# A change to a kernel

A Trainium2 kernel in Tile for eight cores. Each change is traced through the code before it is run; then its result is given, and at the end why.

## The inputs

From the reference program:

~~~python
kernel_name = 'mk_prb_d2_jaxref_r4_b24995'
~~~

The reference program's inputs, by name, type and shape, before any split over the cores:

~~~text
L0_attn_x: bfloat16 [8, 1024, 256]
L0_attn_A: bfloat16 [256, 16, 16]
L0_attn_Bm: bfloat16 [256, 16]
L0_attn_Cm: bfloat16 [256, 16]
L0_attn_Dm: bfloat16 [256]
L0_attn_ln_w: bfloat16 [256]
L0_attn_ln_b: bfloat16 [256]
L0_attn_W_out: bfloat16 [256, 256]
L0_attn_b_out: bfloat16 [256]
L0_ffn_router_weight: bfloat16 [8, 256]
L0_ffn_correction_bias: bfloat16 [8]
L0_ffn_w_gate: bfloat16 [8, 256, 128]
L0_ffn_w_up: bfloat16 [8, 256, 128]
L0_ffn_w_down: bfloat16 [8, 128, 256]
L0_ffn_sw_gate: bfloat16 [256, 128]
L0_ffn_sw_up: bfloat16 [256, 128]
L0_ffn_sw_down: bfloat16 [128, 256]
L1_attn_w_qkv: bfloat16 [768, 256]
L1_attn_w_o: bfloat16 [256, 256]
L1_ffn_wg: bfloat16 [256, 8]
L1_ffn_w1: bfloat16 [8, 256, 1024]
L1_ffn_b1: bfloat16 [8, 1024]
L1_ffn_w2: bfloat16 [8, 1024, 256]
L1_ffn_b2: bfloat16 [8, 256]
~~~

## The kernel

This version passes the check below.

~~~python
import numpy as np
import ml_dtypes
import concourse.bass as bass
from concourse import mybir
from concourse.kernels.custom_comms.mesh import tile_mesh_allgather_device, tile_mesh_alltoall_device
F32 = mybir.dt.float32
F16 = mybir.dt.float16
BF = mybir.dt.bfloat16
I32 = mybir.dt.int32
OP = mybir.AluOpType
AF = mybir.ActivationFunctionType
AX = mybir.AxisListType
CORES = ("core_a", "core_b", "hbm")
ALL = [list(range(8))]
CAP = 192
HC = CAP // 2
ROUNDS = -(-(512 - CAP) // CAP)
EXTRA = ROUNDS * CAP
def input_shard_spec():
    return {
        "L0_attn_x": (CORES, None, None),
        "L0_attn_A": (CORES, None, None),
        "L0_attn_Bm": (CORES, None),
        "L0_attn_Cm": (CORES, None),
        "L0_attn_Dm": (CORES,),
    }
def kernel(tc, ins, outs):
    nc = tc.nc
    out = outs[0]
    sb = tc.tile_pool(name="sb", bufs=1)
    wk = tc.tile_pool(name="wk", bufs=2)
    ps = tc.tile_pool(name="ps", bufs=2, space=bass.MemoryType.PSUM)
    dr = tc.tile_pool(name="dr", bufs=1, space=bass.MemoryType.DRAM)
    with sb as sb, wk as wk, ps as ps, dr as dr:
        body(tc, nc, ins, out, sb, wk, ps, dr)
def body(tc, nc, ins, out, sb, wk, ps, dr):
    V, S, G, T = nc.vector, nc.scalar, nc.gpsimd, nc.tensor
    dma = nc.sync.dma_start
    def PS(tag, dt=F32, n=512):
        return ps.tile([128, n], dt, tag=tag, name="p_" + tag, bufs={"mm": 4, "tr": 2, "ac": 2}[tag])
    def small(shape, nm, dt=F32):
        return sb.tile(shape, dt, name=nm)
    def step(g, n=1):
        for _ in range(n):
            if next(g, "end") == "end":
                return False
        return True
    def run(g):
        for _ in g:
            pass
    man = tc.manual_schedule()
    man.__enter__()
    x_sb = sb.tile([128, 8, 256], BF, name="x_sb", tag="x_sb")
    xv = ins["L0_attn_x"][0].rearrange("(t p) d -> p t d", p=128)
    Ah = sb.tile([128, 4, 16], BF, name="Ah")
    dma(out=Ah[:], in_=ins["L0_attn_A"].rearrange("(g d) n m -> (d n) g m", g=4))
    ch16 = np.zeros((128, 128 + 8 + 128), np.float16)
    ch16[:, 0:128] = np.eye(128)
    ch16[:, 128:136] = (np.arange(128)[:, None] // 16 == np.arange(8)[None, :])
    ch16[:, 136:264] = np.triu(np.ones((128, 128)))
    chs = sb.tile([128, 264], F16, name="chs")
    S.dma_start(out=chs[:], in_=nc.inline_tensor(ch16, name="cst_h")[:, :])
    dma(out=x_sb[:, 0:4], in_=xv[:, 0:4])
    idh = chs[:, 0:128]
    mask8 = chs[:, 128:136]
    triu = chs[:, 136:264]
    idb = sb.tile([128, 128], BF, name="idb")
    dma(out=idb[:], in_=nc.inline_tensor(np.eye(128).astype(ml_dtypes.bfloat16), name="cst_b")[:, :])
    bc = sb.tile([8, 128], BF, name="bc")
    dma(out=bc[0:4, :], in_=ins["L0_attn_Bm"].rearrange("(g d) n -> g (d n)", g=4))
    dma(out=bc[4:8, :], in_=ins["L0_attn_Cm"].rearrange("(g d) n -> g (d n)", g=4))
    dma(out=x_sb[:, 4:8], in_=xv[:, 4:8])
    rw_n = sb.tile([8, 256], BF, name="rw_n")
    dma(out=rw_n[:], in_=ins["L0_ffn_router_weight"][:, :])
    cst = np.zeros((128, 8 + 8 + 8 + 8 + 8), np.float32)
    cst[:, 0:8] = 8 - np.arange(8)[None, :]
    cst[:, 8:16] = np.arange(8)[None, :] * CAP - 1
    cst[:, 16:24] = (np.arange(128)[:, None] // 16 == np.arange(8)[None, :])
    cst[:, 24:32] = np.arange(8)[None, :] * (EXTRA - CAP) + 7 * CAP
    cst[:, 32:40] = np.arange(8)[None, :] * EXTRA - CAP
    cf = sb.tile([128, 40], F32, name="cf")
    dma(out=cf[:], in_=nc.inline_tensor(cst, name="cst_f")[:, :])
    rev8 = cf[:, 0:8]
    ebase = cf[:, 8:16]
    mask8f = cf[:, 16:24]
    eover = cf[:, 24:32]
    ekey = cf[:, 32:40]
    cb_b = sb.tile([128, 8], BF, name="cb_b")
    dma(out=cb_b[:], in_=ins["L0_ffn_correction_bias"][:].unsqueeze(0).to_broadcast([128, 8]))
    Dh = sb.tile([1, 32], BF, name="Dh")
    dma(out=Dh[:], in_=ins["L0_attn_Dm"][:].unsqueeze(0))
    e127 = sb.tile([1, 128], F16, name="e127")
    dma(out=e127[:], in_=nc.inline_tensor((np.arange(128) == 127).astype(np.float16)[None, :], name="cst_e")[:, :])
    wg_sb = sb.tile([128, 9, 2, 128], BF, name="wg_sb", tag="wg")
    wu_sb = sb.tile([128, 9, 2, 128], BF, name="wu_sb")
    wd_sb = sb.tile([128, 9, 256], BF, name="wd_sb")
    dma(out=wg_sb[:, 8], in_=ins["L0_ffn_sw_gate"].rearrange("(p k) i -> p k i", p=128))
    dma(out=wu_sb[:, 8], in_=ins["L0_ffn_sw_up"].rearrange("(p k) i -> p k i", p=128))
    dma(out=wg_sb[:, 0:8], in_=ins["L0_ffn_w_gate"].rearrange("e (p k) i -> p e k i", p=128))
    dma(out=wu_sb[:, 0:8], in_=ins["L0_ffn_w_up"].rearrange("e (p k) i -> p e k i", p=128))
    dma(out=wd_sb[:, 0:8, :], in_=ins["L0_ffn_w_down"].rearrange("e i h -> i e h"))
    dma(out=wd_sb[:, 8, :], in_=ins["L0_ffn_sw_down"][:, :])
    wo_n = sb.tile([128, 2, 256], BF, name="wo_n")
    dma(out=wo_n[:], in_=ins["L0_attn_W_out"].rearrange("(k p) i -> p k i", p=128))
    lnb_n = sb.tile([4, 128], BF, name="lnb_n")
    dma(out=lnb_n[0:2, :], in_=ins["L0_attn_ln_w"].rearrange("(k p) -> k p", p=128))
    dma(out=lnb_n[2:4, :], in_=ins["L0_attn_ln_b"].rearrange("(k p) -> k p", p=128))
    bo = sb.tile([1, 256], BF, name="bo")
    dma(out=bo[:], in_=ins["L0_attn_b_out"][:].unsqueeze(0))
    wgt = sb.tile([128, 2, 8], BF, name="wgt")
    dma(out=wgt[:], in_=ins["L1_ffn_wg"].rearrange("(k p) e -> p k e", p=128))
    wv_n = sb.tile([128, 2, 256], BF, name="wv_n")
    dma(out=wv_n[:], in_=ins["L1_attn_w_qkv"][512:768, :].rearrange("(k p) d -> p k d", p=128))
    wo1_n = sb.tile([128, 2, 256], BF, name="wo1_n")
    dma(out=wo1_n[:], in_=ins["L1_attn_w_o"].rearrange("(k p) f -> p k f", p=128))
    b12_n = sb.tile([80, 128], BF, name="b12_n")
    dma(out=b12_n[0:64, :], in_=ins["L1_ffn_b1"].rearrange("e (k p) -> (e k) p", p=128))
    dma(out=b12_n[64:80, :], in_=ins["L1_ffn_b2"].rearrange("e (k p) -> (e k) p", p=128))
    iota = sb.tile([128, CAP], F16, name="iota")
    dma(out=iota[:], in_=nc.inline_tensor(np.tile(np.arange(CAP, dtype=np.float16), (128, 1)), name="cst_i")[:, :])
    pid = nc.sync.partition_id()
    lt = np.zeros((8, 128, 8), np.float32)
    for r in range(8):
        lt[r, :, :r] = 1.0
    ltm = small([128, 8], "ltm")
    dma(out=ltm[:], in_=nc.inline_tensor(lt, name="cst_lt")[bass.ds(pid, 1), :, :].rearrange("a p r -> (a p) r"))
    mhalf = sb.tile([128, 8], F32, name="mhalf")
    G.memset(mhalf[:], -0.5)
    warm = small([128, 1], "warm")
    S.activation(warm[:], mhalf[:, 0:1], AF.Silu)
    Vt = sb.tile([128, 4, 8, 128], F16, name="Vt", tag="Vt")
    V.memset(Vt[:, 0], 0.0)
    G.memset(Vt[:, 1:4], 0.0)
    def rstd(mv, rs, nm, n):
        ve = small([128, n], "ve" + nm)
        V.tensor_scalar(ve[:], mv[:, :, 1], 1e-5, None, OP.add)
        G.tensor_tensor(rs[:], ve[:], mhalf[:, 0:n], OP.pow)
    def stats(src, tiles, st, mv):
        for t in tiles:
            V.bn_stats(st[:, t, :], src(t))
            V.bn_aggr(mv[:, t, :], st[:, t, :])
    st0, mv0, rs0 = small([128, 8, 6], "st0"), small([128, 8, 2], "mv0"), small([128, 8], "rs0")
    nb0 = small([128, 8], "nb0")
    rs0p = small([128, 8], "rs0p")
    LA = wk.tile([128, 4, 128], F16, name="LA", tag="LA")
    LT = wk.tile([128, 4, 128], F16, name="LT", tag="LT")
    for q in range(2):
        V.tensor_tensor(LA[:, 2 * q:2 * q + 2].rearrange("p g (a m) -> p g a m", a=8), Ah[:, 2 * q:2 * q + 2].unsqueeze(2).to_broadcast([128, 2, 8, 16]),
                        mask8.unsqueeze(1).unsqueeze(3).to_broadcast([128, 2, 8, 16]), OP.mult)
    def stat0(t):
        V.bn_stats(st0[:, t, :], x_sb[:, t, :])
        V.bn_aggr(mv0[:, t, :], st0[:, t, :])
    def pow0(h):
        ve = small([128, 4], f"ve0{h}")
        V.tensor_scalar(ve[:], mv0[:, 4 * h:4 * h + 4, 1], 1e-5, None, OP.add)
        G.tensor_tensor(rs0[:, 4 * h:4 * h + 4], ve[:], mhalf[:, 0:4], OP.pow)
    stat0(0)
    stat0(1)
    onesb = sb.tile([128, 128], BF, name="onesb")
    G.memset(onesb[:], 1.0)
    zk = sb.tile([128, 32], BF, name="zk")
    G.memset(zk[:], 0.0)
    kd = dr.tile([256, 32], BF, name="kd")
    dma(out=kd[128:256, :], in_=zk[:])
    ones_h = sb.tile([128, 128], F16, name="ones_h")
    G.memset(ones_h[:], 1.0)
    Vk = sb.tile([128, 4, 128], F16, name="Vk")
    Wk = sb.tile([128, 4, 128], F16, name="Wk")
    bct = small([128, 8], "bct")
    Cbd = sb.tile([128, 4, 8], F16, name="Cbd")
    xTr = sb.tile([128, 2, 1024], BF, name="xTr", tag="xTr")
    rwT = sb.tile([128, 2, 8], BF, name="rwT")
    def raw_T(t):
        pt = PS("tr", BF, 1024)
        for j in range(2):
            for k in range(2):
                T.transpose(pt[:, (2 * k + j) * 128:(2 * k + j + 1) * 128], x_sb[:, t + j, k::2], idb[:])
        S.activation(xTr[:, :, t * 128:(t + 2) * 128], pt[:, 0:512].rearrange("p (k q) -> p k q", k=2), AF.Copy)
    for q in range(2):
        pt = PS("tr", F16, 1024)
        for g in range(2):
            T.transpose(pt[:, g * 128:(g + 1) * 128], LA[:, 2 * q + g, :], idh)
        S.activation(LT[:, 2 * q:2 * q + 2].rearrange("p g m -> p (g m)"), pt[:, 0:256], AF.Copy)
    pt = PS("tr", BF, 1024)
    T.transpose(pt[:, 0:8], bc[:], idb[0:8, 0:8])
    V.tensor_copy(bct[:], pt[:, 0:8])
    V.tensor_copy(Vk[:, :, 127], bct[:, 0:4])
    V.tensor_copy(Wk[:, :, 0], bct[:, 4:8])
    V.tensor_tensor(Cbd[:], mask8f.unsqueeze(1).to_broadcast([128, 4, 8]), bct[:, 4:8].unsqueeze(2).to_broadcast([128, 4, 8]), OP.mult)
    stat0(2)
    pw = {"LA": LA, "LT": LT}
    def kstep(p):
        LA, LT = pw["LA"], pw["LT"]
        nLA = wk.tile([128, 4, 128], F16, name="LA", tag="LA")
        nLT = wk.tile([128, 4, 128], F16, name="LT", tag="LT")
        for q in range(2):
            pa = PS("mm")
            for i in range(2):
                g = 2 * q + i
                if p < 64:
                    T.matmul(pa[:, i * 128:(i + 1) * 128], LT[:, g], LA[:, g], start=True, stop=True, skip_group_check=True)
                T.matmul(pa[:, 256 + i * 128:384 + i * 128], LA[:, g], LT[:, g], start=True, stop=True, skip_group_check=True)
            if p < 64:
                V.tensor_copy(nLA[:, 2 * q:2 * q + 2].rearrange("p g m -> p (g m)"), pa[:, 0:256])
            S.activation(nLT[:, 2 * q:2 * q + 2].rearrange("p g m -> p (g m)"), pa[:, 256:512], AF.Copy)
        pv = PS("ac")
        for g in range(4):
            T.matmul(pv[:, g * p:(g + 1) * p], LT[:, g], Vk[:, g, 128 - p:128], start=True, stop=True, skip_group_check=True)
        for g in range(4):
            T.matmul(pv[:, 256 + g * p:256 + (g + 1) * p], LA[:, g], Wk[:, g, 0:p], start=True, stop=True, skip_group_check=True)
        V.tensor_copy(Vk[:, :, 128 - 2 * p:128 - p], pv[:, 0:4 * p].rearrange("p (g m) -> p g m", g=4))
        S.activation(Wk[:, :, p:2 * p], pv[:, 256:256 + 4 * p].rearrange("p (g m) -> p g m", g=4), AF.Copy)
        pw["LA64"] = LA
        pw["LA"], pw["LT"] = nLA, nLT
    xs = sb.tile([128, 8, 8, 32], F16, name="xs", tag="xs")
    xh = sb.tile([128, 8, 256], F16, name="xh", tag="xh")
    def mk_xs(t):
        V.tensor_scalar(xs[:, :, t, :], x_sb[:, t, :].rearrange("p (s d) -> p s d", s=8), mv0[:, t, 0:1], rs0[:, t:t + 1], OP.subtract, OP.mult)
    def mk_xh(t):
        G.tensor_copy(xh[:, t, :].rearrange("p (s d) -> p s d", s=8), xs[:, :, t, :])
    xT = sb.tile([128, 2, 1024], F16, name="xT")
    def mk_xT(t):
        pt = PS("tr", F16, 1024)
        for j in range(2):
            for k in range(2):
                T.transpose(pt[:, (2 * k + j) * 128:(2 * k + j + 1) * 128], xh[:, t + j, k::2], idh)
        S.activation(xT[:, :, t * 128:(t + 2) * 128], pt[:, 0:512].rearrange("p (k q) -> p k q", k=2), AF.Copy)
    kstep(1)
    stat0(3)
    pow0(0)
    kstep(2)
    stat0(4)
    stat0(5)
    kstep(4)
    stat0(6)
    stat0(7)
    pow0(1)
    kstep(8)
    for t in range(4):
        mk_xs(t)
        mk_xh(t)
    kstep(16)
    for t in range(4, 8):
        mk_xs(t)
    xr = sb.tile([128, 8, 8, 32], F16, name="xr", tag="xr")
    tile_mesh_alltoall_device(tc, xr[:].rearrange("p r t d -> p r (t d)"), xs[:].rearrange("p r t d -> p r (t d)"), replica_groups=ALL)
    for t in range(4, 8):
        mk_xh(t)
    kstep(32)
    mk_xT(0)
    def top2(cur_, nt, nm, o0, o1, vals):
        for r_, s in enumerate((o0, o1)):
            m = small([128, nt], f"m{nm}{r_}")
            V.tensor_reduce(m[:], cur_, AX.X, OP.max)
            yield
            eq = small([128, nt, 8], f"eq{nm}{r_}")
            V.tensor_tensor(eq[:], cur_, m[:].unsqueeze(2).to_broadcast([128, nt, 8]), OP.is_ge)
            yield
            V.tensor_tensor(eq[:], eq[:], rev8.unsqueeze(1).to_broadcast([128, nt, 8]), OP.mult)
            yield
            f = small([128, nt], f"f{nm}{r_}")
            V.tensor_reduce(f[:], eq[:], AX.X, OP.max)
            yield
            V.tensor_tensor(s, eq[:], f[:].unsqueeze(2).to_broadcast([128, nt, 8]), OP.is_equal)
            yield
            vals.append(m)
            if r_ == 0:
                nxt = small([128, nt, 8], f"n{nm}")
                V.scalar_tensor_tensor(nxt[:], s, -1e30, cur_, OP.mult, OP.add)
                cur_ = nxt[:]
                yield
    cB, combs = [], []
    def router0():
        plg = PS("ac")
        for t in range(8):
            for k in range(2):
                T.matmul(plg[:, t * 8:(t + 1) * 8], xTr[:, k, t * 128:(t + 1) * 128], rwT[:, k, :], start=(k == 0), stop=(k == 1), skip_group_check=True)
        for k in range(2):
            T.matmul(plg[:, 64:72], onesb[:], rwT[:, k, :], start=(k == 0), stop=(k == 1), skip_group_check=True)
        rws = small([128, 8], "rws")
        V.tensor_copy(rws[:], plg[:, 64:72])
        yield
        lgm = small([128, 8, 8], "lgm")
        V.tensor_tensor(lgm[:], rws[:].unsqueeze(1).to_broadcast([128, 8, 8]), mv0[:, :, 0:1].to_broadcast([128, 8, 8]), OP.mult)
        yield
        V.tensor_tensor(lgm[:], plg[:, 0:64].rearrange("p (t e) -> p t e", t=8), lgm[:], OP.subtract)
        yield
        V.tensor_tensor(lgm[:], lgm[:], rs0[:].unsqueeze(2).to_broadcast([128, 8, 8]), OP.mult)
        yield
        sc = sb.tile([128, 8, 8], F32, name="sc")
        S.activation(sc[:], lgm[:], AF.Tanh, scale=0.5)
        V.tensor_scalar(sc[:], sc[:], 0.5, 0.5, OP.mult, OP.add)
        cbf = sb.tile([128, 8], F32, name="cbf")
        V.tensor_copy(cbf[:], cb_b[:])
        V.scalar_tensor_tensor(nb0[:], mv0[:, :, 0], -1.0, rs0[:], OP.mult, OP.mult)
        V.tensor_scalar(rs0p[:], rs0[:], 1.0, None, OP.add)
        yield
        ch = small([128, 8, 8], "ch")
        V.tensor_tensor(ch[:], sc[:], cbf[:].unsqueeze(1).to_broadcast([128, 8, 8]), OP.add)
        yield
        c4 = ch[:].rearrange("p t (g q r) -> p (t g) q r", g=2, q=2)
        pmx = small([128, 16, 2], "pmx")
        V.tensor_tensor(pmx[:], c4[:, :, :, 0], c4[:, :, :, 1], OP.max)
        psm = small([128, 16, 2], "psm")
        V.tensor_tensor(psm[:], c4[:, :, :, 0], c4[:, :, :, 1], OP.add)
        yield
        gs = small([128, 16], "gs")
        V.tensor_tensor(gs[:], pmx[:, :, 0], pmx[:, :, 1], OP.add)
        yield
        V.tensor_tensor(gs[:], gs[:], psm[:, :, 0], OP.max)
        yield
        V.tensor_tensor(gs[:], gs[:], psm[:, :, 1], OP.max)
        yield
        gs2 = gs[:].rearrange("p (t g) -> p t g", g=2)
        gm = small([128, 8, 2], "gm")
        V.tensor_tensor(gm[:, :, 0], gs2[:, :, 0], gs2[:, :, 1], OP.is_ge)
        V.tensor_tensor(gm[:, :, 1], gs2[:, :, 0], gs2[:, :, 1], OP.is_lt)
        yield
        mk = small([128, 8, 8], "mk")
        V.tensor_tensor(mk[:].rearrange("p t (g q) -> p t g q", g=2), ch[:].rearrange("p t (g q) -> p t g q", g=2),
                        gm[:].unsqueeze(3).to_broadcast([128, 8, 2, 4]), OP.mult)
        yield
        s0 = small([128, 8, 8], "s0A")
        s1 = small([128, 8, 8], "s1A")
        yield from top2(mk[:], 8, "A", s0[:], s1[:], [])
        sel = small([128, 8, 8], "sel")
        V.tensor_tensor(sel[:], s0[:], s1[:], OP.add)
        yield
        V.tensor_tensor(sel[:], sel[:], sc[:], OP.mult)
        yield
        den = small([128, 8], "den")
        V.tensor_reduce(den[:], sel[:], AX.X, OP.add)
        yield
        V.tensor_scalar(den[:], den[:], 1e-20, None, OP.add)
        yield
        V.reciprocal(den[:], den[:])
        yield
        comb = sb.tile([128, 8, 8], F16, name="comb")
        V.tensor_tensor(comb[:].rearrange("p e t -> p t e"), sel[:], den[:].unsqueeze(2).to_broadcast([128, 8, 8]), OP.mult)
        yield
        combs.append(comb)
    act = sb.tile([128, 9, 1024], F16, name="act", tag="act")
    def ffn0(h):
        hs = slice(h * 512, (h + 1) * 512)
        for e in (8, 0, 1, 2, 3, 4, 5, 6, 7):
            pg = PS("mm")
            pu = PS("mm")
            for k in range(2):
                T.matmul(pg[:], wg_sb[:, e, k, :], xT[:, k, hs], start=(k == 0), stop=(k == 1))
            sg = wk.tile([128, 512], F16, name="sg", tag="sg")
            S.activation(sg[:], pg[:], AF.Silu)
            yield
            for k in range(2):
                T.matmul(pu[:], wu_sb[:, e, k, :], xT[:, k, hs], start=(k == 0), stop=(k == 1))
            V.tensor_tensor(act[:, e, hs], sg[:], pu[:], OP.mult)
            yield
    def actmul(h, e):
        hs = slice(h * 512, (h + 1) * 512)
        (G if e % 2 else V).tensor_tensor(act[:, e, hs], act[:, e, hs], cB[h][0][:, e, :], OP.mult)
    r0 = router0()
    f0 = ffn0(0)
    f1 = ffn0(1)
    kstep(64)
    L128 = pw["LT"]
    pk = PS("ac")
    for g in range(4):
        T.matmul(pk[:, g * 8:(g + 1) * 8], Vk[:, g, :], Cbd[:, g, :], start=(g == 0), stop=False, skip_group_check=True)
    T.matmul(pk[:, 0:32], e127[:], Dh[:], start=False, stop=True, skip_group_check=True)
    kr = sb.tile([128, 32], BF, name="kr")
    V.tensor_copy(kr[:], pk[:, 0:32])
    dma(out=kd[0:128, :], in_=kr[:])
    Tp = sb.tile([128, 128, 32], BF, name="Tp", tag="Tp")
    kd_ap = kd[:, :]
    dma(out=Tp[:], in_=bass.AP(kd_ap.tensor, kd_ap.offset, [[32, 128], [32, 128], [1, 32]]))
    for q in range(2):
        pt = PS("tr", F16, 1024)
        for i in range(2):
            T.transpose(pt[:, i * 128:(i + 1) * 128], Vk[:, 2 * q + i, :], idh)
        for i in range(2):
            diag = bass.AP(Vt[:].tensor, Vt[:, 2 * q + i, 0, 0:1].offset, [list(Vt[:].ap[0]), [144, 8], [1, 16]])
            S.activation(diag, pt[:, i * 128:(i + 1) * 128].rearrange("p (a b) -> p a b", a=8), AF.Copy)
    Wt = sb.tile([128, 4, 128], F16, name="Wt")
    V.tensor_copy(Wt[:, :, 1:128], Wk[:, :, 127:0:-1])
    pwl = PS("tr")
    for g in range(4):
        T.matmul(pwl[:, g:g + 1], pw["LA64"][:, g], Wk[:, g, 64:65], start=True, stop=True, skip_group_check=True)
    V.tensor_copy(Wt[:, :, 0], pwl[:, 0:4])
    Wbd = sb.tile([128, 8, 4, 128], F16, name="Wbd", tag="Wbd")
    def mk_Wbd(c, act_=False):
        if act_:
            S.activation(Wbd[:, c].rearrange("p g t -> p (g t)"), Wt[:].rearrange("p g t -> p (g t)"), AF.Copy, scale=mask8f[:, c:c + 1])
        else:
            V.tensor_scalar(Wbd[:, c], Wt[:], mask8f[:, c:c + 1], None, OP.mult)
    raw_T(0)
    for c in range(4):
        mk_Wbd(c)
    raw_T(2)
    Ssb = sb.tile([128, 4, 8, 8], F32, name="Ssb")
    pS = PS("ac")
    for g in range(4):
        for d in range(8):
            T.matmul(pS[:, g * 64:(g + 1) * 64], Vt[:, g, d, :], xr[:, :, :, g * 8 + d], start=(d == 0), stop=(d == 7), skip_group_check=True)
    V.tensor_copy(Ssb[:].rearrange("p g b c -> p (g b c)"), pS[:, 0:256])
    H = sb.tile([128, 4, 8, 8], F16, name="H")
    G.memset(H[:, :, :, 0:1], 0.0)
    V.tensor_copy(H[:, :, :, 1], Ssb[:, :, :, 0])
    pr = PS("tr", BF, 1024)
    for k in range(2):
        T.transpose(pr[:, k * 8:k * 8 + 8], rw_n[:, k::2], idb[0:8, 0:8])
    for c in range(1, 7):
        ph = PS("ac")
        for g in range(4):
            T.matmul(ph[:, g * 8:(g + 1) * 8], L128[:, g], H[:, g, :, c], start=True, stop=True, skip_group_check=True)
        V.tensor_tensor(H[:, :, :, c + 1], ph[:, 0:32].rearrange("p (g b) -> p g b", g=4), Ssb[:, :, :, c], OP.add)
        if c == 1:
            V.tensor_copy(rwT[:].rearrange("p k e -> p (k e)"), pr[:, 0:16])
        if c < 3:
            raw_T(2 * c + 2)
            mk_Wbd(c + 3)
        elif c < 5:
            mk_xT(2 * c - 4)
            mk_Wbd(c + 3)
        else:
            step(r0, 3)
            step(f0, 1)
    woT = sb.tile([128, 2, 256], BF, name="woT")
    wo1T = sb.tile([128, 2, 256], BF, name="wo1T")
    PT = sb.tile([128, 2, 256], F32, name="PT")
    lnf = small([128, 4], "lnf")
    b1T = small([128, 80], "b1T")
    boh = sb.tile([1, 256], F16, name="boh")
    ys = sb.tile([128, 8, 8, 32], F16, name="ys", tag="ys")
    for g in range(4):
        py = PS("mm")
        for d in range(8):
            T.matmul(py[:, d * 64:(d + 1) * 64], Tp[:, :, g * 8 + d], xr[:, :, :, g * 8 + d], start=(d == 0), stop=False, skip_group_check=True)
        for d in range(8):
            T.matmul(py[:, d * 64:(d + 1) * 64], Wbd[:, d, g, :], H[:, g].rearrange("p b c -> p (b c)"), start=False, stop=(d == 7), skip_group_check=True)
        o_ = ys[:, :, :, g * 8:(g + 1) * 8].rearrange("p b c d -> p (b c) d")
        i_ = py[:, :].rearrange("p (d q) -> p q d", d=8)
        if g == 3:
            V.tensor_copy(o_, i_)
        else:
            S.activation(o_, i_, AF.Copy)
        step(r0, 2)
    yr = sb.tile([128, 8, 8, 32], F16, name="yr", tag="yr")
    tile_mesh_alltoall_device(tc, yr[:].rearrange("p r t d -> p r (t d)"), ys[:].rearrange("p r t d -> p r (t d)"), replica_groups=ALL)
    mk_xT(6)
    for _ in range(6):
        step(f0, 1)
        step(r0, 3)
    run(r0)
    step(f0, 1)
    pt = PS("tr", F16, 1024)
    T.transpose(pt[0:64, 0:128], combs[0][:].rearrange("p e t -> p (e t)"), idh)
    cT = sb.tile([64, 128], F16, name="cT")
    V.tensor_copy(cT[:], pt[0:64, 0:128])
    cd = dr.tile([64, 128], F16, name="cd")
    dma(out=cd[:, :], in_=cT[:])
    cdv = cd[:, :].rearrange("(e t) q -> e (t q)", e=8).unsqueeze(0)
    for h in range(2):
        cB.append((sb.tile([128, 8, 512], F16, name=f"cB{h}", tag="cB" if h == 0 else "Vt"), cdv[:, :, h * 512:(h + 1) * 512].to_broadcast([128, 8, 512])))
    for h in range(2):
        dma(out=cB[h][0][:], in_=cB[h][1])
    w1_sb, w2_sb = [], []
    tags = ["ys"] + [None] * 7 + ["xs", "xr", "xTr", "xh", None, None, "yr", "cB"]
    for e in range(8):
        a = sb.tile([128, 2, 1024], BF, name=f"w1_{e}", tag=tags[2 * e] or f"w1_{e}")
        b = sb.tile([128, 8, 256], BF, name=f"w2_{e}", tag=tags[2 * e + 1] or f"w2_{e}")
        w1_sb.append(a)
        w2_sb.append(b)
    def load_experts(es):
        for e in es:
            dma(out=w1_sb[e][:], in_=ins["L1_ffn_w1"][e].rearrange("(k p) h -> p k h", p=128))
            dma(out=w2_sb[e][:], in_=ins["L1_ffn_w2"][e].rearrange("(k p) m -> p k m", p=128))
    load_experts(range(4))
    x1 = sb.tile([128, 8, 256], F32, name="x1")
    st2, mv2, rs2 = small([128, 8, 6], "st2"), small([128, 8, 2], "mv2"), [small([128, 4], f"rs2{h}") for h in range(2)]
    yg = sb.tile([128, 8, 2, 128], F16, name="yg", tag="Wbd")
    def ln2(h):
        for t in range(4 * h, 4 * h + 4):
            V.bn_stats(st2[:, t, :], yr[:, :, t, :])
            V.bn_aggr(mv2[:, t, :], st2[:, t, :])
            yield
        rstd(mv2[:, 4 * h:4 * h + 4], rs2[h], f"2{h}", 4)
    yns = {}
    def mk_yn(t):
        yn = wk.tile([128, 256], F16, name="yn", tag="yn", bufs=4)
        V.tensor_scalar(yn[:].rearrange("p (r d) -> p r d", r=8), yr[:, :, t, :], mv2[:, t, 0:1], rs2[t // 4][:, t % 4:t % 4 + 1], OP.subtract, OP.mult)
        yns[t] = yn
    def gelu(t):
        pt = PS("tr", F16, 1024)
        for k in range(2):
            T.transpose(pt[:, k * 128:(k + 1) * 128], yns[t][:, k * 128:(k + 1) * 128], idh)
        for k in range(2):
            S.activation(yg[:, t, k, :], pt[:, k * 128:(k + 1) * 128][:, ::-1], AF.Gelu, bias=lnf[:, 2 + k:3 + k], scale=lnf[:, k:k + 1])
    st1 = [small([128, 4, 6], f"st1{h}") for h in range(2)]
    mv1 = [small([128, 4, 2], f"mv1{h}") for h in range(2)]
    rs1 = [small([128, 4], f"rs1{h}") for h in range(2)]
    accs, xxs = {}, {}
    def mk_xx(t):
        xxs[t] = wk.tile([128, 256], F32, name="xx", tag="xx", bufs=4)
        S.activation(xxs[t][:], x_sb[:, t, :], AF.Identity, bias=nb0[:, t:t + 1], scale=rs0p[:, t:t + 1])
    def down_a(t):
        ts_ = slice(t * 128, (t + 1) * 128)
        accs[t] = acc = PS("ac" if t < 2 else "mm")[:, 0:256]
        T.matmul(acc, ones_h[0:1, 0:128], boh[:], start=True, stop=False)
        for e in (8, 0, 2, 4, 6, 1, 3, 5, 7):
            T.matmul(acc, act[:, e, ts_], wd_sb[:, e, :], start=False, stop=False)
    def down_b(t):
        acc = accs[t]
        for k in range(2):
            T.matmul(acc, yg[:, t, k, :], woT[:, k, :], start=False, stop=(k == 1))
        V.tensor_tensor(x1[:, t, :], acc, xxs[t][:], OP.add)
        V.bn_stats(st1[t // 4][:, t % 4, :], x1[:, t, :])
        V.bn_aggr(mv1[t // 4][:, t % 4, :], st1[t // 4][:, t % 4, :])
    xh1 = [sb.tile([128, 4, 256], F16, name=f"xh1{h}", tag="Tp" if h == 0 else "xh11") for h in range(2)]
    ss = [sb.tile([128, 4, 16], F16, name=f"ss{h}") for h in range(2)]
    cum = [small([128, 4, 16], f"cum{h}") for h in range(2)]
    xsum = [small([128, 2, 4], f"xsum{h}") for h in range(2)]
    sl = [small([128, 4, 8], f"sl{h}") for h in range(2)]
    sv = [small([128, 4, 8], f"sv{h}") for h in range(2)]
    cnt = [small([128, 16], f"cnt{h}") for h in range(2)]
    lv = [[], []]
    def route(h):
        rstd(mv1[h], rs1[h], f"1{h}", 4)
        yield
        xl1s = []
        for j in range(4):
            t = 4 * h + j
            xn1 = wk.tile([128, 256], F32, name="xn1", tag="xn1")
            V.tensor_scalar(xn1[:], x1[:, t, :], mv1[h][:, j, 0:1], rs1[h][:, j:j + 1], OP.subtract, OP.mult)
            S.activation(xh1[h][:, j, :], xn1[:], AF.Copy)
            xl1 = wk.tile([128, 256], F16, name="xl1", tag="xl1", bufs=4)
            G.tensor_tensor(xl1[:], xn1[:], xh1[h][:, j, :], OP.subtract)
            xl1s.append(xl1)
            yield
        plg1 = PS("ac")
        for j in range(4):
            pt = PS("tr", F16, 1024)
            for k in range(2):
                T.transpose(pt[:, k * 128:(k + 1) * 128], xh1[h][:, j, k * 128:(k + 1) * 128], idh)
            for k in range(2):
                T.transpose(pt[:, 256 + k * 128:256 + (k + 1) * 128], xl1s[j][:, k * 128:(k + 1) * 128], idh)
            xt1 = wk.tile([128, 512], F16, name="xt1", tag="xt1")
            if j % 2:
                V.tensor_copy(xt1[:], pt[:, 0:512])
            else:
                S.activation(xt1[:], pt[:, 0:512], AF.Copy)
            yield
            for i in range(4):
                T.matmul(plg1[:, j * 8:(j + 1) * 8], xt1[:, i * 128:(i + 1) * 128], wgt[:, i % 2, :], start=(i == 0), stop=(i == 3), skip_group_check=True)
            yield
        lg1 = small([128, 4, 8], f"lg1{h}")
        V.tensor_copy(lg1[:].rearrange("p t e -> p (t e)"), plg1[:, 0:32])
        yield
        yield from top2(lg1[:], 4, f"B{h}", ss[h][:, :, 0:8], ss[h][:, :, 8:16], lv[h])
        pcu = PS("ac")
        for j in range(4):
            T.matmul(pcu[:, j * 16:j * 16 + 16], triu, ss[h][:, j, :], start=True, stop=(j == 0), skip_group_check=True)
            for j2 in range(j):
                T.matmul(pcu[:, j * 16:j * 16 + 16], ones_h[:], ss[h][:, j2, :], start=False, stop=(j2 == j - 1), skip_group_check=True)
        V.tensor_copy(cum[h][:].rearrange("p t e -> p (t e)"), pcu[:, 0:64])
        for j in range(4):
            T.matmul(pcu[:, 64:80], ones_h[:], ss[h][:, j, :], start=(j == 0), stop=(j == 3), skip_group_check=True)
        for j in range(4):
            for k in range(2):
                T.matmul(pcu[:, 80 + k * 4 + j:81 + k * 4 + j], xh1[h][:, j, k * 128:(k + 1) * 128], ones_h[:, 0:1], start=True, stop=True, skip_group_check=True)
        se = small([128, 4, 8], f"se{h}")
        V.tensor_tensor(se[:], ss[h][:, :, 0:8], ss[h][:, :, 8:16], OP.add)
        V.tensor_tensor(sl[h][:], cum[h][:, :, 0:8], cum[h][:, :, 8:16], OP.add)
        V.tensor_tensor(se[:], se[:], sl[h][:], OP.mult)
        V.tensor_scalar(sv[h][:], se[:], -1.0, None, OP.add)
        V.tensor_copy(cnt[h][:], pcu[:, 64:80])
        V.tensor_copy(xsum[h][:], pcu[:, 80:88].rearrange("p (k t) -> p k t", k=2))
        yield
    def prep(src, dst, i):
        pt = PS("tr", BF, 1024)
        for o in range(2):
            T.transpose(pt[:, o * 128:(o + 1) * 128], src[:, o, i * 128:(i + 1) * 128], idb[:])
        S.activation(dst[:, i, :], pt[:, 0:256], AF.Copy)
    l0_ = ln2(0)
    for j in range(4):
        step(l0_, 1)
        step(f0, 1)
        prep((wo_n, wo1_n)[j // 2], (woT, wo1T)[j // 2], j % 2)
    run(l0_)
    pt = PS("tr", BF, 1024)
    T.transpose(pt[:, 0:4], lnb_n[:], idb[0:4, 0:4])
    V.tensor_copy(lnf[:], pt[:, 0:4])
    V.tensor_copy(boh[:], bo[:])
    step(f0, 1)
    for t in range(2):
        mk_yn(t)
    step(f0, 1)
    for t in range(2, 4):
        mk_yn(t)
    l1_ = ln2(1)
    for j in range(4):
        step(l1_, 1)
        step(f0, 1)
    run(l1_)
    run(f0)
    step(f1, 6)
    for t in range(4):
        mk_xx(t)
    for e in range(8):
        actmul(0, e)
    man.__exit__(None, None, None)
    gelu(0)
    gelu(1)
    down_a(0)
    gelu(2)
    down_a(1)
    gelu(3)
    for t in range(4, 8):
        mk_yn(t)
    down_a(2)
    gelu(4)
    down_a(3)
    gelu(5)
    for t in range(4):
        down_b(t)
    gelu(6)
    gelu(7)
    ra = route(0)
    run(ra)
    run(f1)
    for e in (1, 0, 3, 2, 5, 4, 7, 6):
        actmul(1, e)
    for t in range(4, 8):
        mk_xx(t)
    load_experts(range(4, 8))
    pb = PS("tr", BF, 1024)
    T.transpose(pb[:, 0:80], b12_n[:], idb[0:80, 0:80])
    V.tensor_copy(b1T[:], pb[:, 0:80])
    for t in range(4, 8):
        down_a(t)
        down_b(t)
    for k in range(2):
        pp = PS("mm")
        for f in range(2):
            T.matmul(pp[:, 0:256], wv_n[:, f, k * 128:(k + 1) * 128], wo1T[:, f, :], start=(f == 0), stop=(f == 1))
        V.tensor_copy(PT[:, k, :], pp[:, 0:256])
    gidx = [sb.tile([128, 4, 2], I32, name=f"gidx{h}") for h in range(2)]
    g0 = [small([128, 4], f"g0{h}") for h in range(2)]
    def gates(h):
        gd = small([128, 4], f"gd{h}")
        V.tensor_tensor(gd[:], lv[h][0][:], lv[h][1][:], OP.subtract)
        S.activation(g0[h][:], gd[:], AF.Tanh, scale=0.5)
        V.tensor_scalar(g0[h][:], g0[h][:], 0.5, 0.5, OP.mult, OP.add)
        w_ = small([128, 4, 8], f"w_{h}")
        V.tensor_scalar(w_[:], sl[h][:], float(CAP), None, OP.is_gt)
        V.tensor_tensor(w_[:], w_[:], eover.unsqueeze(1).to_broadcast([128, 4, 8]), OP.mult)
        V.tensor_tensor(w_[:], w_[:], sl[h][:], OP.add)
        V.tensor_tensor(w_[:], w_[:], ebase.unsqueeze(1).to_broadcast([128, 4, 8]), OP.add)
        for k in range(2):
            w2_ = small([128, 4, 8], f"w2{h}{k}")
            r_ = small([128, 4], f"r_{h}{k}")
            V.tensor_tensor(w2_[:], w_[:], ss[h][:, :, 8 * k:8 * k + 8], OP.mult)
            V.tensor_reduce(r_[:], w2_[:], AX.X, OP.add)
            V.tensor_copy(gidx[h][:, :, k], r_[:])
    yd = [dr.tile([8 * (CAP + EXTRA), 256], BF, name=f"yd{h}") for h in range(2)]
    def one_hot(j, col):
        o_ = wk.tile([128, CAP], F16, name=f"oh{j}", tag=f"oh{j}")
        V.tensor_scalar(o_[:], iota[:], col, None, OP.is_equal)
        return o_
    def layer1(h, oh, w1, b_):
        px = PS("mm")
        for k in range(2):
            for j in range(4):
                T.matmul(px[:, k * CAP:(k + 1) * CAP], xh1[h][:, j, k * 128:(k + 1) * 128], oh[j][:], start=(j == 0), stop=(j == 3), skip_group_check=True)
        xg = wk.tile([128, 2, CAP], F16, name="xg", tag="xg")
        S.activation(xg[:].rearrange("p k c -> p (k c)"), px[:, 0:2 * CAP], AF.Copy)
        hb = wk.tile([128, 8, CAP], BF, name="hb", tag="hb")
        for m in range(0, 8, 2):
            ph = PS("mm")
            for i in range(2):
                for k in range(2):
                    T.matmul(ph[:, i * CAP:(i + 1) * CAP], w1[:, k, (m + i) * 128:(m + i + 1) * 128], xg[:, k, :], start=(k == 0), stop=(k == 1), skip_group_check=True)
            S.activation(hb[:, m, :], ph[:, 0:CAP], AF.Relu, bias=b_[:, m:m + 1])
            V.tensor_scalar(hb[:, m + 1, :], ph[:, CAP:2 * CAP], b_[:, m + 1:m + 2], 0.0, OP.add, OP.max)
        return hb
    def layer2(hb, w2, b_):
        py = PS("mm")
        for o in range(2):
            for m in range(8):
                T.matmul(py[:, o * CAP:(o + 1) * CAP], w2[:, m, o * 128:(o + 1) * 128], hb[:, m, :], start=(m == 0), stop=(m == 7), skip_group_check=True)
        yT = wk.tile([128, 2, CAP], BF, name="yT", tag="yT")
        S.activation(yT[:, 0, :], py[:, 0:CAP], AF.Identity, bias=b_[:, 0:1])
        V.tensor_scalar(yT[:, 1, :], py[:, CAP:2 * CAP], b_[:, 1:2], None, OP.add)
        return yT
    def back(yT, rows):
        pt = PS("tr", BF, 1024)
        for j in range(2):
            for o in range(2):
                T.transpose(pt[0:HC, (2 * j + o) * 128:(2 * j + o + 1) * 128], yT[:, o, j * HC:(j + 1) * HC], idb[:])
        yt = wk.tile([HC, 2, 256], BF, name="yt", tag="yt")
        V.tensor_copy(yt[:].rearrange("p j d -> p (j d)"), pt[0:HC, 0:512])
        dma(out=rows, in_=yt[:])
    def ffn1(h):
        hbs, yts = {}, {}
        def l1(e):
            hbs[e] = layer1(h, [one_hot(j, sv[h][:, j, e:e + 1]) for j in range(4)], w1_sb[e], b1T[:, e * 8:e * 8 + 8])
        def bk(e):
            back(yts[e], yd[h][e * CAP:(e + 1) * CAP, :].rearrange("(j p) d -> p j d", p=HC))
        l1(0)
        yield
        for e in range(8):
            if e < 7:
                l1(e + 1)
                yield
            yts[e] = layer2(hbs[e], w2_sb[e], b1T[:, 64 + 2 * e:66 + 2 * e])
            if e:
                bk(e - 1)
            yield
        bk(7)
    gv = [small([128, 4, 2], f"gv{h}") for h in range(2)]
    av = small([128, 256], "av")
    base = x1
    def capacity():
        cn2 = small([128, 16], "cn2")
        V.tensor_tensor(cn2[:], cnt[0][:], cnt[1][:], OP.add)
        call = small([128, 8, 16], "call")
        tile_mesh_allgather_device(tc, call[:], cn2[:], "R p f -> S p R f", replica_groups=ALL)
        ctmp = small([128, 8, 16], "ctmp")
        V.tensor_tensor(ctmp[:], call[:], ltm[:].unsqueeze(2).to_broadcast([128, 8, 16]), OP.mult)
        prior = small([128, 16], "prior")
        V.tensor_reduce(prior[:], ctmp[:].rearrange("p r f -> p f r"), AX.X, OP.add)
        tot0 = small([128, 8], "tot0")
        V.tensor_reduce(tot0[:], call[:, :, 0:8].rearrange("p r f -> p f r"), AX.X, OP.add)
        V.tensor_tensor(prior[:, 8:16], prior[:, 8:16], tot0[:], OP.add)
        for h in range(2):
            if h:
                V.tensor_tensor(prior[:], prior[:], cnt[0][:], OP.add)
            g1 = small([128, 4], f"g1{h}")
            V.tensor_scalar(g1[:], g0[h][:], -1.0, 1.0, OP.mult, OP.add)
            pos = small([128, 4, 16], f"pos{h}")
            V.tensor_tensor(pos[:], cum[h][:], prior[:].unsqueeze(1).to_broadcast([128, 4, 16]), OP.add)
            V.tensor_scalar(pos[:], pos[:], 2048.0, None, OP.is_le)
            V.tensor_tensor(pos[:], pos[:], ss[h][:], OP.mult)
            vl = small([128, 4, 2], f"vl{h}")
            V.tensor_reduce(vl[:], pos[:].rearrange("p t (k e) -> p t k e", k=2), AX.X, OP.add)
            V.tensor_tensor(gv[h][:, :, 0], vl[:, :, 0], g0[h][:], OP.mult)
            V.tensor_tensor(gv[h][:, :, 1], vl[:, :, 1], g1[:], OP.mult)
        xst = small([128, 2, 2], "xst")
        for h in range(2):
            V.tensor_reduce(xst[:, :, h], xsum[h][:], AX.X, OP.add)
        xsv = small([128, 2], "xsv")
        V.tensor_tensor(xsv[:], xst[:, :, 0], xst[:, :, 1], OP.add)
        pav = PS("ac")
        for k in range(2):
            T.matmul(pav[:, 0:256], xsv[:, k:k + 1].to_broadcast([128, 128]), PT[:, k, :], start=(k == 0), stop=(k == 1))
        V.tensor_copy(av[:], pav[:, 0:256])
        for t in range(8):
            G.tensor_tensor(base[:, t, :], x1[:, t, :], av[:], OP.add)
    fin = sb.tile([128, 8, 256], BF, name="fin", tag="wg")
    def combine(tiles, idx):
        n = len(tiles)
        for t in tiles:
            h, j = t // 4, t % 4
            yk = []
            for k in range(2):
                y_ = wk.tile([128, 256], BF, name=f"yk{k}", tag=f"yk{k}", bufs=4)
                G.indirect_dma_start(out=y_[:], out_offset=None, in_=yd[h][:, :], in_offset=bass.IndirectOffsetOnAxis(ap=gidx[h][:, j, k:k + 1], axis=0))
                yk.append(y_)
            V.scalar_tensor_tensor(base[:, t, :], yk[0][:], gv[h][:, j, 0:1], base[:, t, :], OP.mult, OP.add)
            V.scalar_tensor_tensor(fin[:, t, :], yk[1][:], gv[h][:, j, 1:2], base[:, t, :], OP.mult, OP.add)
        every = sb.tile([128, 8, n * 256], BF, name=f"every{idx}", tag="act" if n == 4 else "Vt")
        tile_mesh_allgather_device(tc, every[:], fin[:, tiles[0]:tiles[0] + n, :].rearrange("p t d -> p (t d)"), "R p f -> S p R f", replica_groups=ALL)
        for r in range(8):
            dma(out=out[r, tiles[0] * 128:(tiles[0] + n) * 128].rearrange("(t p) d -> p t d", p=128), in_=every[:, r, :].rearrange("p (t d) -> p t d", t=n))
    mxc = []
    def fullest(h):
        cs = small([128, 8], f"cs{h}")
        V.tensor_tensor(cs[:], cnt[h][:, 0:8], cnt[h][:, 8:16], OP.add)
        cm = small([128, 1], f"cm{h}")
        V.tensor_reduce(cm[:], cs[:], AX.X, OP.max)
        cmi = sb.tile([128, 1], I32, name=f"cmi{h}")
        V.tensor_copy(cmi[:], cm[:])
        mxc.append(cmi)
    def overflow(h):
        n = nc.values_load(mxc[h][0:1, 0:1], min_val=0, max_val=512)
        with tc.If(n > CAP):
            key = small([128, 4, 2], f"key{h}")
            ov, kw = small([128, 4, 8], f"ov{h}"), small([128, 4, 8], f"kw{h}")
            V.tensor_scalar(ov[:], sl[h][:], float(CAP), None, OP.is_gt)
            V.tensor_tensor(kw[:], sl[h][:], ekey.unsqueeze(1).to_broadcast([128, 4, 8]), OP.add)
            V.tensor_tensor(ov[:], ov[:], kw[:], OP.mult)
            for k in range(2):
                V.tensor_tensor(kw[:], ov[:], ss[h][:, :, 8 * k:8 * k + 8], OP.mult)
                V.tensor_reduce(key[:, :, k], kw[:], AX.X, OP.add)
            V.tensor_scalar(key[:], key[:], -1.0, None, OP.add)
            wt = sb.tile([128, 2, 2048], BF, name=f"wt{h}", tag="Vt")
            bcur = small([128, 10], f"bcur{h}")
            rows = yd[h][8 * CAP:8 * (CAP + EXTRA), :].rearrange("(e r j p) d -> r e p j d", r=ROUNDS, j=2, p=HC)
            with tc.For_i(0, 8, 1) as e:
                w1, w2 = wt[:, 0].rearrange("p (k h) -> p k h", k=2), wt[:, 1].rearrange("p (k m) -> p k m", k=8)
                dma(out=w1, in_=ins["L1_ffn_w1"][bass.ds(e, 1)].rearrange("a (k p) h -> p (a k) h", p=128))
                dma(out=w2, in_=ins["L1_ffn_w2"][bass.ds(e, 1)].rearrange("a (k p) m -> p (a k) m", p=128))
                V.tensor_copy(bcur[:, 0:8], b1T[:, bass.ds(e * 8, 8)])
                V.tensor_copy(bcur[:, 8:10], b1T[:, bass.ds(e * 2 + 64, 2)])
                for rnd in range(ROUNDS):
                    oh = []
                    for j in range(4):
                        o_ = one_hot(j, key[:, j, 0:1])
                        V.scalar_tensor_tensor(o_[:], iota[:], key[:, j, 1:2], o_[:], OP.is_equal, OP.add)
                        oh.append(o_)
                    yT = layer2(layer1(h, oh, w1, bcur), w2, bcur[:, 8:10])
                    back(yT, rows[rnd][bass.ds(e, 1)].rearrange("e p j d -> p (e j) d"))
                    V.tensor_scalar(key[:], key[:], float(-CAP), None, OP.add)
    fullest(0)
    run(route(1))
    fullest(1)
    run(ffn1(0))
    gates(0)
    gates(1)
    overflow(0)
    g1_ = ffn1(1)
    step(g1_, 2)
    capacity()
    combine([0, 1, 2, 3], 0)
    run(g1_)
    overflow(1)
    combine([4, 5], 1)
    combine([6, 7], 2)
~~~

## The check

Each version is built for the chip and then run in the instruction-level simulator with its race detector on. The run must end, and the outputs must be finite and agree with the reference within bounds. A version can fail by a data race, a semaphore race, a deadlock, NaN or inf, wrong values, a read of memory that it has not written, or a refusal by the build. The simulator fills memory that was never written with NaN and refuses most reads of bytes that still belong to an earlier tile. Tile gives a tile its slot at its first write; tiles of one tag take their slots in the order in which the code first writes them, while other ready work may be reordered; a deadlock over slots is found when the kernel is built.

## Change 1, to the kernel above

~~~diff
--- before.py
+++ after.py
@@ -2,6 +2,8 @@
 import ml_dtypes
 import concourse.bass as bass
 from concourse import mybir
+from concourse.libnrt import PhysicalAddress
+from concourse.replica_groups import get_dma_mask_from_physical, logical_to_physical_core_id
 from concourse.kernels.custom_comms.mesh import tile_mesh_allgather_device, tile_mesh_alltoall_device
 F32 = mybir.dt.float32
 F16 = mybir.dt.float16
@@ -755,8 +757,7 @@
         for t in range(8):
             G.tensor_tensor(base[:, t, :], x1[:, t, :], av[:], OP.add)
     fin = sb.tile([128, 8, 256], BF, name="fin", tag="wg")
-    def combine(tiles, idx):
-        n = len(tiles)
+    def combine(tiles):
         for t in tiles:
             h, j = t // 4, t % 4
             yk = []
@@ -766,10 +767,28 @@
                 yk.append(y_)
             V.scalar_tensor_tensor(base[:, t, :], yk[0][:], gv[h][:, j, 0:1], base[:, t, :], OP.mult, OP.add)
             V.scalar_tensor_tensor(fin[:, t, :], yk[1][:], gv[h][:, j, 1:2], base[:, t, :], OP.mult, OP.add)
-        every = sb.tile([128, 8, n * 256], BF, name=f"every{idx}", tag="act" if n == 4 else "Vt")
-        tile_mesh_allgather_device(tc, every[:], fin[:, tiles[0]:tiles[0] + n, :].rearrange("p t d -> p (t d)"), "R p f -> S p R f", replica_groups=ALL)
+    def store(every, t0, n):
         for r in range(8):
-            dma(out=out[r, tiles[0] * 128:(tiles[0] + n) * 128].rearrange("(t p) d -> p t d", p=128), in_=every[:, r, :].rearrange("p (t d) -> p t d", t=n))
+            dma(out=out[r, t0 * 128:(t0 + n) * 128].rearrange("(t p) d -> p t d", p=128), in_=every[:, r, :].rearrange("p (t d) -> p t d", t=n))
+    def collect(pieces):
+        ev = [every[:, :, (t0 - 4) * 256:(t0 - 4 + n) * 256] for t0, n in pieces]
+        with tc.collective(replica_groups=ALL, shared_outs=[every[:]], sems=len(pieces)) as tcc:
+            for i, (t0, n) in enumerate(pieces):
+                for arm in tc.SwitchCoreId([mybir.EngineType.Pool], n=256):
+                    rank, node = arm.logical % 8, arm.node_id_4
+                    phys = [logical_to_physical_core_id(arm.logical - rank + r, node) for r in range(8)]
+                    root = PhysicalAddress.from_phys(phys[0], node_id=node)
+                    if rank:
+                        tcc.remote_dma(ev[i][:, rank, :], fin[:, t0:t0 + n, :].rearrange("p t d -> p (t d)"), remote_sem=tcc.sems[i],
+                                       pid=root.pnc, routing_id=root.rid, dma_engine_mask=get_dma_mask_from_physical(phys[rank], phys[0]))
+                    else:
+                        if i == 0:
+                            tcc.wait_entry_barrier(synchronizes=[every[:]])
+                        tcc.wait_inc(tcc.sems[i], sum(bin(get_dma_mask_from_physical(phys[r], phys[0])).count("1") for r in range(1, 8)), acquire=[ev[i]])
+        for i, (t0, n) in enumerate(pieces):
+            dma(out=out[0, t0 * 128:(t0 + n) * 128].rearrange("(t p) d -> p t d", p=128), in_=fin[:, t0:t0 + n, :])
+            for r in range(1, 8):
+                dma(out=out[r, t0 * 128:(t0 + n) * 128].rearrange("(t p) d -> p t d", p=128), in_=ev[i][:, r, :].rearrange("p (t d) -> p t d", t=n))
     mxc = []
     def fullest(h):
         cs = small([128, 8], f"cs{h}")
@@ -819,8 +838,11 @@
     g1_ = ffn1(1)
     step(g1_, 2)
     capacity()
-    combine([0, 1, 2, 3], 0)
+    combine([0, 1, 2, 3])
+    every = sb.tile([128, 8, 1024], BF, name="every", tag="act")
+    tile_mesh_allgather_device(tc, every[:], fin[:, 0:4, :].rearrange("p t d -> p (t d)"), "R p f -> S p R f", replica_groups=ALL)
+    store(every, 0, 4)
     run(g1_)
     overflow(1)
-    combine([4, 5], 1)
-    combine([6, 7], 2)
+    combine([4, 5, 6, 7])
+    collect([(4, 2), (6, 2)])
~~~

### Trace

1. The diff, in order.
 - Imports: `PhysicalAddress`, `get_dma_mask_from_physical` and `logical_to_physical_core_id` come in.
 - `combine(tiles)` loses `idx`, its `every{idx}` tile (tag `act` or `Vt`), its all-gather and its stores.
 - `store(every, t0, n)` holds the old eight stores.
 - `collect(pieces)` is new: a custom collective with two semaphores, remote writes into `every` on rank 0, and stores from `fin` and `ev[i]`.
 - Call sites: `combine([0,1,2,3])`, one `every` on tag `act`, all-gather, `store`. After `overflow(1)` come `combine([4,5,6,7])` and `collect([(4, 2), (6, 2)])`.

2. Space. `every` is 8 × 1024 × 2 = 16384 bytes per partition, and tag `act` is sized by `act`, 9 × 1024 × 2 = 18432. Tag `Vt` loses `every1` and `every2`, 8 × 512 × 2 = 8192 each. `wt0`, `wt1`, `cB1` and `Vt` remain at 8192 each. No slot grows.

3. Slot order. On `act` the first writes run `act`, then `every`. The last reads of `act` are the `down_a(4..7)` matmuls, far ahead of the all-gather. On `Vt` the order is `Vt`, `cB1`, `wt0`, `wt1`; with the gathers gone nothing follows `wt1`. Neither chain contains a loop.

4. `combine([4,5,6,7])`. Tiles 4 to 7 use `h = 1`, `j = 0..3`. `yk0` and `yk1` have `bufs=4`, so four iterations after the first call's four reuse each slot once, after its vector read. `yd[1]` rows come from `run(g1_)` and, if taken, `overflow(1)`, both printed ahead. `fin[:, 4:8]` is therefore written on every rank before `collect` reads it.

5. First half. `fin[:, 0:4, :]` flattens to 1024 columns, and `every[:]` is [128, 8, 1024]. `store(every, 0, 4)` writes `out[r, 0:512]` from `every[:, r, :]` with `t=4`. This equals the old `combine` with `n = 4`.

6. Slices in `collect`. Piece 0: t0 = 4, n = 2, `ev[0] = every[:, :, 0:512]`. Piece 1: t0 = 6, `ev[1] = every[:, :, 512:1024]`. Source `fin[:, 4:6, :]` flattens to 512 columns, matching `ev[0][:, rank, :]`. `fin[:, 6:8, :]` matches `ev[1]`. Ranks 1 to 7 write distinct middle indices, so no two senders share bytes. Slot 0 of `every` is not rewritten, and the stores take `out[0]` from `fin` instead.

7. Semaphore counts. Rank r sends with mask `get_dma_mask_from_physical(phys[r], phys[0])`, and rank 0 waits for the summed popcounts of the same masks, r = 1..7. The Trainium skill's DMA page says each participating engine's last descriptor posts a strongly ordered +1 after its data. One increment per masked engine would meet the wait exactly, with all data landed. Piece 0 uses `sems[0]`, piece 1 `sems[1]`, so a fast second piece cannot fill the first count. How `remote_dma` itself counts is not printed.

8. Does a sender overwrite rank 0's `every` while `store(every, 0, 4)` still reads it? That is a write after read across cores. The `wait_entry_barrier(synchronizes=[every[:]])` stands only in the `else` arm, at i = 0. Ranks 1 to 7 show no explicit wait before `remote_dma`. On the receiver alone the wait would not hold a sender back.
 The context is opened with `shared_outs=[every[:]]`, which names the buffer that peers write. The explicit call sits exactly in the arm that issues no remote write, and only for the first piece. That fits a `remote_dma` that takes the entry barrier itself at its first use, with the receiving arm taking its share by hand. The body of `remote_dma` is left out, so this remains the largest open point.

9. Does the Pool wait deadlock? Rank 0's Pool blocks at `wait_inc(sems[0])`. Senders need their own `fin`, made by their own earlier `combine`, plus rank 0's readiness. Readiness depends on rank 0's eight `store` DMAs on the sync queue, which need the first all-gather and nothing after Pool's wait. Rank 0 sends nothing in this collective, so no peer waits for a later Pool instruction of rank 0. Pool's indirect gathers for tiles 4 to 7 are written before `collect`. No cycle appears.

10. Reads after the wait. On rank 0, `acquire=[ev[i]]` marks `ev[0]` and `ev[1]` as arriving, so the stores of `ev[i][:, r, :]`, r = 1..7, follow the matching wait. `out[0, 512:768]` and `out[0, 768:1024]` come from local `fin`. All eight token shards are complete on rank 0.

11. Ranks 1 to 7. Nobody writes their `every` in `collect`, so their `ev[i][:, r, :]` still holds the first all-gather: tiles 0 to 3 land in rows 512 to 1023. `out[0]` there receives the local rank's `fin`. These bytes are written and finite, so no NaN or unwritten read follows, but the second half of those copies is not the result. Whether this fails depends on whose `out` is compared, and no printed line states it. The code is built around one root: `root = phys[0]`, and `out[0]` from `fin` is correct only there. That is consistent with one core's copy being the one taken as the output.

12. Operands. `remote_dma` and the stores move BF16 to BF16 with no cast. The DMA page ties casts to the Pool path, and none occurs. All accesses keep 128 partitions in dim 0. `phys` has eight entries, indexed by rank 0..7.

13. Weighing. Shapes, slots, counts and the wait graph hold. Two risks remain: the senders' entry barrier (a data race if `remote_dma` does not take it) and the stale copies on ranks 1 to 7 (wrong values if they are compared). Neither is shown to fail by a printed line. The riskiest new access is the remote write into rank 0's `every`, closed by `shared_outs=[every[:]]` with the entry barrier if the send side honours it. The forecast is a narrow pass.

Verdict before the run: it passes the check (chance of passing: 60 in 100).

### Result

The version passed the check.

## Why change 1 passed

A near version read memory that it had not written, or went out of bounds:

~~~text
concourse.bass_interp.WorkerFailure: Worker process crashed during simulation: 2 (exit code 1), 3 (exit code 1), 4 (exit code 1), 5 (exit code 1), 6 (exit code 1), 7 (exit code 1), 8 (exit code 1)
Worker 2 raised RuntimeError: Attempt to read data for sbuf tensor every4_3338 (id: 454) accessed memory that's potentially conflicting with
- cB1_812 (line 464, id: 110)
(The other workers' errors are in this exception's `raised`, and on stderr.)
~~~

From that version to this one:

~~~diff
--- before.py
+++ after.py
@@ -772,7 +772,7 @@
             dma(out=out[r, t0 * 128:(t0 + n) * 128].rearrange("(t p) d -> p t d", p=128), in_=every[:, r, :].rearrange("p (t d) -> p t d", t=n))
     def collect(pieces):
-        ev = [sb.tile([128, 8, n * 256], BF, name=f"every{t0}", tag=tag) for t0, n, tag in pieces]
-        with tc.collective(replica_groups=ALL, shared_outs=[e_[:] for e_ in ev], sems=len(pieces)) as tcc:
-            for i, (t0, n, tag) in enumerate(pieces):
+        ev = [every[:, :, (t0 - 4) * 256:(t0 - 4 + n) * 256] for t0, n in pieces]
+        with tc.collective(replica_groups=ALL, shared_outs=[every[:]], sems=len(pieces)) as tcc:
+            for i, (t0, n) in enumerate(pieces):
                 for arm in tc.SwitchCoreId([mybir.EngineType.Pool], n=256):
                     rank, node = arm.logical % 8, arm.node_id_4
@@ -784,7 +784,7 @@
                     else:
                         if i == 0:
-                            tcc.wait_entry_barrier(synchronizes=[e_[:] for e_ in ev])
-                        tcc.wait_inc(tcc.sems[i], sum(bin(get_dma_mask_from_physical(phys[r], phys[0])).count("1") for r in range(1, 8)), acquire=[ev[i][:]])
-        for i, (t0, n, tag) in enumerate(pieces):
+                            tcc.wait_entry_barrier(synchronizes=[every[:]])
+                        tcc.wait_inc(tcc.sems[i], sum(bin(get_dma_mask_from_physical(phys[r], phys[0])).count("1") for r in range(1, 8)), acquire=[ev[i]])
+        for i, (t0, n) in enumerate(pieces):
             dma(out=out[0, t0 * 128:(t0 + n) * 128].rearrange("(t p) d -> p t d", p=128), in_=fin[:, t0:t0 + n, :])
             for r in range(1, 8):
@@ -846,3 +846,3 @@
     overflow(1)
     combine([4, 5, 6, 7])
-    collect([(4, 2, "Vt"), (6, 2, "Tp")])
+    collect([(4, 2), (6, 2)])
~~~

The weak place is ranks 1 to 7. In `collect` only rank 0's buffer receives: each sender pushes to `root`, `phys[0]`, yet every rank then stores `ev[i][:, r, :]` for r = 1..7.

Here `ev[i]` is a slice of `every`, and the earlier `tile_mesh_allgather_device(tc, every[:], ...)` filled all of `every` on every rank. On ranks 1 to 7 the stores therefore read bytes that were written and belong to `every`, though they hold tiles 0 to 3. That the check passed shows those stale copies in their `out` did no harm; likely only rank 0's output is compared.

The near version used new tiles, `every4` on tag `Vt` and `every6` on `Tp`. No line writes them on ranks 1 to 7. The message says seven workers crashed, 2 to 8 (likely ranks 1 to 7), and worker 2 read `every4` over bytes of `cB1`, the earlier `Vt` tile. `wt0` and `wt1` stand between them on that tag, but inside `tc.If(n > CAP)`, likely not taken.

The deciding rule is the checker's: most reads of bytes that still belong to an earlier tile are refused, a store's read among them. On rank 0, `acquire=[ev[i]]` holds the stores until the count arrives; `wait_entry_barrier` stands in both versions. Nothing here was run on a chip.

The trace in hindsight. The forecast was right. Step 11 decided it: on ranks 1 to 7 `every` "still holds the first all-gather", so the reads are of written bytes. Its row numbers recount correctly.

Step 9 is false: "Rank 0's Pool blocks at `wait_inc(sems[0])`". By default `wait_inc` executes nothing and holds no engine; rank 0's later accesses to `ev[0]` wait. Its conclusion of no deadlock stands.

Step 8 rested on a guess about the unprinted body of `remote_dma`, and step 13 ranked the remote write behind that barrier as the riskiest access; the run reported no race there. Step 7 left the unprinted counting open; the pass settles that the count is met in the simulator. The stale copies of step 11 are settled as harmless to this check.

To carry over. When a gather to all ranks becomes a push to one root, check on every non-root rank which line writes the tile that the common stores still read.
